# A change to a kernel

A Trainium2 kernel in Tile. Each change is traced through the code before it is run; then its result is given, and at the end why.

## The reference

~~~python
import numpy as np
import jax
import jax.numpy as jnp
def _softmax(x, axis=-1):
    return jax.nn.softmax(x, axis=axis)
def _gelu(x):
    return jax.nn.gelu(x, approximate=True)
def _silu(x):
    return jax.nn.silu(x)
def _sigmoid(x):
    return jax.nn.sigmoid(x)
def _layernorm(x, axis=-1, eps=1e-05):
    m = jnp.mean(x, axis=axis, keepdims=True)
    v = jnp.var(x, axis=axis, keepdims=True)
    return (x - m) / jnp.sqrt(v + eps)
def _scatter_add(tgt, idx, src, axis=0):
    return tgt.at[idx].add(src)
def _segment_sum(src, seg, n):
    return jax.ops.segment_sum(src, seg, n)
kernel_name = 'mk_prb_d1_jaxref_r8_fd708a'
def setup_inputs(seed: int=0):
    np.random.seed(seed)
    _w = jnp.asarray
    def _L0_attn_setup():
        import jax, jax.numpy as jnp
        import numpy as np
        N_HEADS = 16
        LOCAL_WINDOW = 64
        ROPE_BASE = 10000.0
        def _rotate_half(x):
            x1 = x[..., 0::2]
            x2 = x[..., 1::2]
            return jnp.stack((-x2, x1), axis=-1).reshape(x.shape)
        def _rope_cache(T, hd, dtype):
            half = hd // 2
            inv_freq = 1.0 / ROPE_BASE ** (jnp.arange(half, dtype=dtype) / half)
            t = jnp.arange(T, dtype=dtype)
            freqs = t[:, None] * inv_freq[None, :]
            cos = jnp.repeat(jnp.cos(freqs), 2, axis=-1)
            sin = jnp.repeat(jnp.sin(freqs), 2, axis=-1)
            return (cos, sin)
        key = jax.random.key(seed)
        k1, k2, k3, k4 = jax.random.split(key, 4)
        B, T, C = (2, 256, 128)
        x = jax.random.normal(k1, (B, T, C), dtype=jnp.float32)
        Wqkv = jax.random.normal(k2, (3 * C, C), dtype=jnp.float32) * 0.02
        Wproj = jax.random.normal(k3, (C, C), dtype=jnp.float32) * 0.02
        bproj = jax.random.normal(k4, (C,), dtype=jnp.float32) * 0.02
        return {'x': x, 'Wqkv': Wqkv, 'Wproj': Wproj, 'bproj': bproj}
    _L0_attn_in = _L0_attn_setup()
    def _L0_ffn_setup():
        import jax, jax.numpy as jnp
        import numpy as np
        NUM_EXPERTS = 8
        TOP_K = 2
        D = 128
        H = 4 * D
        B, S = (4, 256)
        key = jax.random.key(seed)
        ks = jax.random.split(key, 8)
        s = 0.02
        return {'x': jax.random.normal(ks[0], (B, S, D), dtype=jnp.float32), 'gate_w': jax.random.normal(ks[1], (NUM_EXPERTS, D), dtype=jnp.float32) * s, 'gate_b': jnp.zeros((NUM_EXPERTS,), dtype=jnp.float32), 'w1': jax.random.normal(ks[2], (NUM_EXPERTS, D, H), dtype=jnp.float32) * s, 'b1': jnp.zeros((NUM_EXPERTS, H), dtype=jnp.float32), 'w2': jax.random.normal(ks[3], (NUM_EXPERTS, H, D), dtype=jnp.float32) * s, 'b2': jnp.zeros((NUM_EXPERTS, D), dtype=jnp.float32)}
    _L0_ffn_in = _L0_ffn_setup()
    _d = {'L0_attn_x': _L0_attn_in['x'], 'L0_attn_Wqkv': _L0_attn_in['Wqkv'], 'L0_attn_Wproj': _L0_attn_in['Wproj'], 'L0_attn_bproj': _L0_attn_in['bproj'], 'L0_ffn_gate_w': _L0_ffn_in['gate_w'], 'L0_ffn_gate_b': _L0_ffn_in['gate_b'], 'L0_ffn_w1': _L0_ffn_in['w1'], 'L0_ffn_b1': _L0_ffn_in['b1'], 'L0_ffn_w2': _L0_ffn_in['w2'], 'L0_ffn_b2': _L0_ffn_in['b2']}
    _x0 = _d['L0_attn_x']
    _d['L0_attn_x'] = jax.random.normal(jax.random.fold_in(jax.random.key(seed), 1), (32, 256, 128), dtype=_x0.dtype)
    del _x0
    return _d
def reference(L0_attn_x, L0_attn_Wqkv, L0_attn_Wproj, L0_attn_bproj, L0_ffn_gate_w, L0_ffn_gate_b, L0_ffn_w1, L0_ffn_b1, L0_ffn_w2, L0_ffn_b2):
    def _L0_attn_ref(x, Wqkv, Wproj, bproj):
        import jax, jax.numpy as jnp
        import numpy as np
        N_HEADS = 16
        LOCAL_WINDOW = 64
        ROPE_BASE = 10000.0
        def _rotate_half(x):
            x1 = x[..., 0::2]
            x2 = x[..., 1::2]
            return jnp.stack((-x2, x1), axis=-1).reshape(x.shape)
        def _rope_cache(T, hd, dtype):
            half = hd // 2
            inv_freq = 1.0 / ROPE_BASE ** (jnp.arange(half, dtype=dtype) / half)
            t = jnp.arange(T, dtype=dtype)
            freqs = t[:, None] * inv_freq[None, :]
            cos = jnp.repeat(jnp.cos(freqs), 2, axis=-1)
            sin = jnp.repeat(jnp.sin(freqs), 2, axis=-1)
            return (cos, sin)
        B, T, C = x.shape
        H = N_HEADS
        hd = C // H
        qkv = (x @ Wqkv.T).reshape(B, T, 3, H, hd).transpose(2, 0, 3, 1, 4)
        q, k, v = (qkv[0], qkv[1], qkv[2])
        cos, sin = _rope_cache(T, hd, x.dtype)
        cos = cos[None, None]
        sin = sin[None, None]
        q = q * cos + _rotate_half(q) * sin
        k = k * cos + _rotate_half(k) * sin
        scale = 1.0 / jnp.sqrt(jnp.asarray(hd, dtype=x.dtype))
        scores = jnp.einsum('bhqd,bhkd->bhqk', q, k) * scale
        i = jnp.arange(T)[:, None]
        j = jnp.arange(T)[None, :]
        allow = (j <= i) & (jnp.abs(i - j) <= LOCAL_WINDOW)
        scores = jnp.where(allow[None, None], scores, jnp.asarray(-jnp.inf, dtype=x.dtype))
        attn = jax.nn.softmax(scores, axis=-1)
        y = jnp.einsum('bhqk,bhkd->bhqd', attn, v)
        y = y.transpose(0, 2, 1, 3).reshape(B, T, C)
        return y @ Wproj.T + bproj
    def _L0_ffn_ref(x, gate_w, gate_b, w1, b1, w2, b2):
        import jax, jax.numpy as jnp
        import numpy as np
        NUM_EXPERTS = 8
        TOP_K = 2
        D = 128
        H = 4 * D
        B, S = (4, 256)
        orig_shape = x.shape
        xf = x.reshape(-1, orig_shape[-1])
        gates = xf @ gate_w.T + gate_b
        weights, indices = jax.lax.top_k(gates, TOP_K)
        weights = jax.nn.softmax(weights, axis=-1)
        out = jnp.zeros_like(xf)
        for e in range(NUM_EXPERTS):
            w_e = jnp.sum(weights * (indices == e), axis=-1, keepdims=True)
            h = jax.nn.gelu(xf @ w1[e] + b1[e], approximate=False)
            out = out + w_e * (h @ w2[e] + b2[e])
        return out.reshape(orig_shape)
    x = L0_attn_x
    xn = _layernorm(x, axis=-1)
    x = x + _L0_attn_ref(xn, L0_attn_Wqkv, L0_attn_Wproj, L0_attn_bproj) + _L0_ffn_ref(xn, L0_ffn_gate_w, L0_ffn_gate_b, L0_ffn_w1, L0_ffn_b1, L0_ffn_w2, L0_ffn_b2)
    return x
_drawn_inputs = setup_inputs
def setup_inputs(seed=0):
    import zlib
    import numpy as np
    out = dict(_drawn_inputs(seed))
    spreads = {'L0_ffn_gate_b': (0.0, 0.1), 'L0_ffn_b1': (0.0, 0.48), 'L0_ffn_b2': (0.0, 0.1)}
    factors = {'L0_attn_Wqkv': 6.39, 'L0_attn_Wproj': 6.27, 'L0_attn_bproj': 2.773}
    for name, (base, spread) in spreads.items():
        noise = np.random.default_rng([zlib.crc32(name.encode()), seed]).standard_normal(out[name].shape)
        drawn = base * np.exp(spread * noise) if base else spread * noise
        out[name] = jnp.asarray(drawn.astype(out[name].dtype))
    for name, factor in factors.items():
        out[name] = (out[name] * factor).astype(out[name].dtype)
    return out
~~~

## The kernel

This version passes the check below. Parts that the changes do not touch are left out, as marked.

~~~python
import math
from contextlib import ExitStack
import numpy as np
import concourse.bass as bass
import concourse.tile as tile
from concourse import mybir
from concourse.masks import make_identity
from concourse._compat import with_exitstack
F32 = mybir.dt.float32
I32 = mybir.dt.int32
BF16 = mybir.dt.bfloat16
AF = mybir.ActivationFunctionType
ALU = mybir.AluOpType
AX = mybir.AxisListType
PSUM = bass.MemoryType.PSUM
P = 128
NH = 16
HD = 8
WIN = 64
T = 256
NE = 8
EPS = 1e-5
ROPE_BASE = 10000.0
NEG = -1.0e30
TB = 512
NT = TB // P
BT = 256
NF, NHB, NHU = 57, 21, 14
NB = NF + NHB
HT = BT // 2
ER = 8192 + HT
NI = NHB - NHU
NG = 4
HB = 64
NR = HB + 12
C_COS = 0
C_SIN = 256
C_HEAD = 512
C_MQ = 516
C_MK = 772
C_PICK = 964
C_PRE = 1220
C_TIE = 1348
C_NUM = 1356
C_BASE = 1364
C_RUN = C_BASE + NE
C_BLK = C_RUN + 17 * NE
C_AT = C_BLK + NB
C_ROW = C_AT + NB
C_VOID = C_ROW + 128
C_ALL = C_VOID + 15
ROW = 130
def constants():
    f = np.float32
    c = np.zeros((P, C_ALL), f)
    p = np.arange(P)
    e = np.arange(NE)
    c[:, C_PRE : C_PRE + P] = p[:, None] < p[None, :]
    c[:, C_TIE : C_TIE + NE] = NE - e
    c[:, C_HEAD : C_HEAD + 4] = (p % 4)[:, None] == np.arange(4)[None, :]
    c[:, C_NUM : C_NUM + NE] = e
    n = np.arange(NB)
    c[:, C_BLK : C_BLK + NB] = np.where(n < NF, n, n - NF)
    c[:, C_AT : C_AT + NB] = np.where(n < NF, BT * n, HT * (n - NF - NHU) + NE * ER)
    c[:, C_ROW : C_ROW + 128] = p[:, None] + P * np.arange(128)[None, :]
    c[:, C_BASE : C_BASE + NE] = ER * e
    c[:, C_RUN : C_RUN + 17 * NE] = np.arange(17 * NE) % 17 > 0
    c[:, C_VOID : C_VOID + 15] = 2 * 8192 + HT * np.arange(15)[None, :] + p[:, None]
    r = (p % HB)[:, None]
    k = np.arange(2 * HB)[None, :]
    ok = (k >= r) & (k <= r + WIN)
    c[:, C_MQ : C_MQ + 2 * HB] = np.where(ok & (k >= HB), f(0), f(NEG))
    c[:, C_MQ + 2 * HB : C_MQ + 4 * HB] = np.where(ok, f(0), f(NEG))
    q = np.arange(HB)[None, :]
    c[:, C_MK : C_MK + HB] = np.where(q >= r, f(0), f(NEG))
    c[:, C_MK + HB : C_MK + 2 * HB] = np.where(q <= r, f(0), f(NEG))
    c[:, C_MK + 2 * HB : C_MK + 3 * HB] = NEG
    for i in range(4):
        at = C_PICK + HB * i
        c[:HB, at : at + HB] = np.eye(HB, dtype=f)
        c[HB + 3 * i : HB + 3 * i + 3, at : at + HB] = 1
    half = HD // 2
    inv = f(1.0) / f(ROPE_BASE) ** (np.arange(half, dtype=f) / f(half))
    freq = np.arange(T, dtype=f)[None, :] * inv[p % 32 // 8][:, None]
    c[:, C_COS : C_COS + T] = np.cos(freq)
    c[:, C_SIN : C_SIN + T] = np.sin(freq) * np.where(p % 8 < 4, f(-1), f(1))[:, None]
    return c, np.zeros((P, 2 * P), f)
@with_exitstack
def tile_layer(
    ctx: ExitStack,
    tc: tile.TileContext,
    x: bass.AP,
    wqkv: bass.AP,
    wproj: bass.AP,
    bproj: bass.AP,
    gate_w: bass.AP,
    gate_b: bass.AP,
    w1: bass.AP,
    b1: bass.AP,
    w2: bass.AP,
    b2: bass.AP,
    cst: bass.AP,
    zero: bass.AP,
    out: bass.AP,
):
    nc = tc.nc
    B, _, D = x.shape
    H = w1.shape[2]
    NHC = H // P
    NU = B * T // TB
    NN = NU * NT
    GN = NN // NG
    WROW = H + NHC * D + D
    xf = x.rearrange("b t d -> (b t) d")
    of = out.rearrange("b t d -> (b t) d")
    keep = ctx.enter_context(tc.tile_pool(name="keep", bufs=1))
    def kept(name, shape, dtype=F32):
        return keep.tile(shape, dtype, tag=name, name=name)
    EN = mybir.EngineType
    ctx.enter_context(
        tc.manual_schedule(engines={EN.PE, EN.DVE, EN.Activation, EN.SP, EN.Pool})
    )
    pools = ExitStack()
    def pool(name, bufs, **kw):
        return pools.enter_context(tc.tile_pool(name=name, bufs=bufs, **kw))
    fixed, work = pool("fixed", 1), pool("work", 2)
    ps_m, ps_s = pool("ps_m", 3, space=PSUM), pool("ps_s", 1, space=PSUM)
    ps_y = pool("ps_y", 1, space=PSUM)
    early = ExitStack()
    xnp = early.enter_context(tc.tile_pool(name="xnp", bufs=1))
    small = early.enter_context(tc.tile_pool(name="small", bufs=2))
    xns = [xnp.tile([P, NT, ROW], F32, tag=f"xn{u}", name=f"xn{u}") for u in range(NU)]
    raw = ExitStack()
    rawp = raw.enter_context(tc.tile_pool(name="raw", bufs=1))
    ident = kept("ident", [P, P])
    make_identity(nc, ident)
    c = kept("c", [P, C_ALL])
    wqkv_n = rawp.tile([P, 3, D], F32, tag="wqkv_n", name="wqkv_n")
    gw_n = rawp.tile([NE, D], F32, tag="gw_n", name="gw_n")
    wproj_n = rawp.tile([P, D], F32, tag="wproj_n", name="wproj_n")
    gb = kept("gb", [P, NE])
    b1_n = kept("b1_n", [NE, H])
    b2_n = rawp.tile([NE, D], F32, tag="b2_n", name="b2_n")
    bp_n = rawp.tile([NE, D], F32, tag="bp_n", name="bp_n")
    nc.scalar.dma_start(out=gw_n, in_=gate_w)
    nc.scalar.dma_start(out=gb, in_=gate_b.partition_broadcast(P))
    nc.scalar.dma_start(out=bp_n, in_=bproj.partition_broadcast(NE))
    nc.scalar.dma_start(out=b2_n, in_=b2)
    xs = [kept(f"x{u}", [P, NT, D]) for u in range(NU)]
    def load_x(u, tiles=slice(0, NT)):
        at = u * TB
        nc.sync.dma_start(
            out=xs[u][:, tiles, :],
            in_=xf[at + tiles.start * P : at + tiles.stop * P, :].rearrange(
                "(n p) d -> p n d", p=P
            ),
        )
    load_x(0, slice(0, 2))
    nc.sync.dma_start(out=wqkv_n, in_=wqkv.rearrange("(t p) c -> p t c", p=P))
    nc.sync.dma_start(out=c[:, 0:C_MQ], in_=cst[:, 0:C_MQ])
    load_x(0, slice(2, 4))
    nc.sync.dma_start(out=c[:, C_MQ:C_PICK], in_=cst[:, C_MQ:C_PICK])
    load_x(1)
    nc.sync.dma_start(out=c[:, C_PICK:C_ALL], in_=cst[:, C_PICK:C_ALL])
    nc.sync.dma_start(out=wproj_n, in_=wproj)
    load_x(2)
    def loads_late():
        for u in range(3, NU):
            yield False
            load_x(u)
            if u == 3:
                nc.sync.dma_start(out=b1_n, in_=b1)
    xs_d = tc.dram_tile([NE * ER + NI * HT, ROW], F32, name="xs_d")
    ys_d = tc.dram_tile([2 * B * T + (NE + NI) * HT, D], F32, name="ys_d")
    w_d = tc.dram_tile([NE, P, WROW], F32, name="w_d")
    b2_d = tc.dram_tile([NE, D], F32, name="b2_d")
    cos = c[:, C_COS : C_COS + T].unsqueeze(1).to_broadcast([P, 2, T])
    sin = c[:, C_SIN : C_SIN + T].unsqueeze(1).to_broadcast([P, 2, T])
    wT = kept("wT", [P, 3, D])
    gwT = kept("gwT", [P, NE])
    wpT = kept("wpT", [P, D])
    nhalf = kept("nhalf", [P, NT])
    w_all = kept("w_all", [P, NN, NE])
    goes = kept("goes", [P, 2, NN, 2], I32)
    slot = kept("slot", [P, NN, 2], I32)
    run = kept("run", [P, NE, GN + 1])
    ends = kept("ends", [1, NE], I32)
    exps = kept("exps", [1, 2, NB], I32)
    b1_b = kept("b1_b", [P, NHC, NB])
    ones = kept("ones", [P, P])
    xnT = [kept(f"xnT{u}", [P, TB]) for u in range(NU)]
    def weights(misc):
        pw = misc("pw")
        for t in range(3):
            nc.tensor.transpose(pw[:, t * D : (t + 1) * D], wqkv_n[:, t, :], ident)
        for t in (1, 0):
            natural = pw[:, t * D : (t + 1) * D].rearrange(
                "p (i s d) -> p i d s", i=4, s=4
            )
            nc.vector.tensor_copy(
                wT[:, t, :].rearrange("p (i d s) -> p i d s", i=4, d=HD), natural
            )
        nc.vector.tensor_copy(wT[:, 2, :], pw[:, 2 * D : 3 * D])
    def weights_gates(misc):
        pw2 = misc("pw2")
        nc.tensor.matmul(pw2[:, 0:NE], lhsT=gw_n, rhs=ident[0:NE, 0:NE], start=True, stop=True)
        nc.vector.tensor_copy(gwT, pw2[:, 0:NE])
    def weights_late(misc):
        pw3 = misc("pw3")
        nc.tensor.transpose(pw3[:, 0:D], wproj_n, ident)
        nc.vector.tensor_copy(wpT, pw3[:, 0:D])
        nc.vector.tensor_add(b2_n, b2_n, bp_n)
        nc.sync.dma_start(out=b2_d[:, :], in_=b2_n)
    mq = kept("mq", [P, 2, 2 * HB], BF16)
    unit = kept("unit", [P, P], BF16)
    unit2 = kept("unit2", [P, HB], BF16)
    pick_i = kept("pick_i", [NR, 4, HB], BF16)
    own, nxt, non = (slice(C_MK + HB * n, C_MK + HB * (n + 1)) for n in range(3))
    def masks():
        nc.vector.tensor_copy(
            mq, c[:, C_MQ : C_MQ + 4 * HB].rearrange("p (n k) -> p n k", n=2)
        )
        nc.vector.tensor_copy(unit2[0:HB, :], ident[0:HB, 0:HB])
        nc.vector.tensor_copy(unit2[HB:P, :], ident[HB:P, HB:P])
    def masks_late():
        nc.vector.tensor_copy(unit, ident)
        nc.vector.tensor_copy(
            pick_i, c[0:NR, C_PICK : C_PICK + 4 * HB].rearrange("p (i k) -> p i k", i=4)
        )
    def norm(u, lo=0, hi=NT):
        tiles, nt, name = slice(lo, hi), hi - lo, f"{u}_{lo}"
        st = small.tile([P, NT, 6], F32, tag="st", name=f"st{name}")
        mv = small.tile([P, NT, 2], F32, tag="mv", name=f"mv{name}")
        for n in range(nt):
            if n % 2 == 0:
                yield True
            nc.vector.bn_stats(st[:, n, :], xs[u][:, lo + n, :])
            nc.vector.bn_aggr(mv[:, n, :], st[:, n, :])
        ve = small.tile([P, NT], F32, tag="ve", name=f"ve{name}")
        nc.vector.tensor_scalar_add(ve[:, 0:nt], mv[:, 0:nt, 1], EPS)
        rstd = small.tile([P, NT], F32, tag="rstd", name=f"rstd{name}")
        att.then(
            lambda: nc.gpsimd.tensor_tensor(rstd[:, 0:nt], ve[:, 0:nt], nhalf[:, 0:nt], ALU.pow)
        )
        yield False
        off = small.tile([P, NT], F32, tag="off", name=f"off{name}")
        nc.vector.scalar_tensor_tensor(
            off[:, 0:nt], mv[:, 0:nt, 0], -1.0, rstd[:, 0:nt], ALU.mult, ALU.mult
        )
        xn = xns[u]
        for n in range(nt):
            if n == 2 and u > 1:
                yield False
            nc.scalar.activation(
                xn[:, lo + n, 0:D], xs[u][:, lo + n, :], AF.Identity,
                bias=off[:, n : n + 1], scale=rstd[:, n : n + 1],
            )
        yield False
        pt = misc(f"pt{name}")
        for n in range(nt):
            nc.tensor.transpose(pt[:, n * P : (n + 1) * P], xn[:, lo + n, 0:D], ident)
        nc.scalar.copy(xnT[u][:, lo * P : hi * P], pt[:, 0 : nt * P])
        yield False
        pg = misc(f"pg{name}")
        for n in range(nt):
            nc.tensor.matmul(
                pg[:, n * NE : (n + 1) * NE], lhsT=xnT[u][:, (lo + n) * P : (lo + n + 1) * P],
# ... lines 268 to 274 left out
    def route(g, rt, misc):
        tiles = slice(g * GN, (g + 1) * GN)
        def temp(name, shape, dtype=F32):
            return rt.tile(shape, dtype, tag=name, name=f"{name}_{g}")
        def wide(a):
            return a.unsqueeze(2).to_broadcast([P, GN, NE])
# ... lines 281 to 321 left out
        nc.vector.tensor_tensor_scan(
            run.rearrange("p e n -> p (e n)"), c[:, C_RUN : C_RUN + NE * (GN + 1)],
            tot.rearrange("p e n -> p (e n)"), 0.0, ALU.mult, ALU.add,
        )
# ... lines 326 to 337 left out
    def blocks(rt, misc):
        yield False
        def temp(name, shape, dtype=F32):
            return rt.tile(shape, dtype, tag=name, name=name)
        after, base = run[:, :, GN], c[:, C_BASE : C_BASE + NE]
        def steps_of(name, more, size):
            n_i = temp(f"{name}_i", [P, NE], I32)
            nc.vector.scalar_tensor_tensor(n_i, after, float(more), base, ALU.add, ALU.subtract)
            nc.vector.tensor_single_scalar(
                n_i, n_i, size.bit_length() - 1, ALU.arith_shift_right
            )
            n = temp(name, [P, NE])
            nc.vector.tensor_copy(n, n_i)
            return n
# ... lines 352 to 354 left out
        def bounds(n, count):
            nc.vector.tensor_tensor_scan(
                f[:, n + 1, :], ones[:, 0:NE], count, 0.0, ALU.mult, ALU.add
            )
            nc.vector.tensor_sub(f[:, n, :], f[:, n + 1, :], count)
# ... lines 360 to 389 left out
        for n, cols in sides:
            blk = c[0:NE, C_BLK + cols.start : C_BLK + cols.stop]
            nc.vector.tensor_scalar(oh[:, cols], blk, fT[:, n : n + 1], None, ALU.is_ge)
            nc.vector.scalar_tensor_tensor(
# ... lines 394 to 417 left out
    def numbers(u, k):
        nc.gpsimd.tensor_copy(
            xns[u][:, :, D:].bitcast(I32), goes[:, k, u * NT : (u + 1) * NT, :]
        )
    def spread_tile(n, k):
        spread.append(
            nc.gpsimd.indirect_dma_start(
                out=xs_d,
                out_offset=bass.IndirectOffsetOnAxis(ap=slot[:, n, k : k + 1], axis=0),
                in_=xns[n // NT][:, n % NT, :],
                in_offset=None,
            )
        )
    def apart(transfers, name):
        transfers = [t.ins for t in transfers]
        for t in transfers:
            tc.add_to_no_dep_group(name, t)
        for t in transfers:
            tc.declare_no_dep(t, group=name, reason="rows of their own")
    class Attention:
        def __init__(self, us, pools):
            self.us = us
            self.work, self.ps_m, self.ps_y, self.ps_s, fixed = pools
            self.fixed = fixed
            self.vsts, self.kms, self.qms, self.rss = [], [], [], []
            self.qk, self.half = {}, {}
            self.seqs = {}
            self.ended = set()
            self.added = set()
            self.warmed = []
            self.later = []
            self.past = []
        def then(self, work):
            self.later.append(work)
        def flush(self):
            for work in self.later:
                work()
            self.later.clear()
        def clear(self, n):
            fixed = self.fixed
            def put(a, value):
                if n == 0:
                    nc.gpsimd.memset(a, value)
                else:
                    some = ident[:, 0:1].to_broadcast(a.shape)
                    nc.scalar.activation(a, some, AF.Identity, bias=value, scale=0.0)
            vst = fixed.tile([P, 3, 4, 2, 32], F32, tag=f"vst{n}", name=f"vst{n}")
            put(vst.rearrange("p n i o k -> p (n i o k)"), 1.0)
            self.vsts.append(vst)
            if n > 0:
                km = fixed.tile([P, 4, HB + T], F32, tag=f"km{n}", name=f"km{n}")
                put(km.rearrange("p s t -> p (s t)"), 0.0)
                self.kms.append(km)
            qm = fixed.tile([P, 4, T], F32, tag=f"qm{n}", name=f"qm{n}")
            put(qm.rearrange("p s t -> p (s t)"), 0.0)
            self.qms.append(qm)
        def masks(self, n):
# ... lines 475 to 478 left out
            for o, kinds in enumerate(((own, nxt, own, nxt), (non, own, nxt, own))):
                rs = fixed.tile([NR, 4, T], BF16, tag=f"rs{n}{o}", name=f"rs{n}{o}")
# ... lines 481 to 487 left out
        def misc(self, name, dtype=F32):
            return self.ps_m.tile(
                [P, 2048 // mybir.dt.size(dtype)], dtype, tag="misc", name=name
            )
        def project(self, u, t, halves=slice(0, 2), alone=False):
# ... lines 493 to 496 left out
            if (u, t) not in self.half:
                self.half[u, t] = [
                    self.work.tile(
                        [P, 2, T], F32, tag=("qT", "kT")[t], name=f"r{name}", bufs=2 + t
                    ),
                    self.work.tile([P, 2, T], F32, tag="rot", name=f"rot{name}"),
# ... lines 503 to 514 left out
        def sum(self, u, t, halves=slice(0, 2)):
            ra, rb = self.half[u, t]
            nc.vector.tensor_add(ra[:, halves, :], ra[:, halves, :], rb[:, halves, :])
            self.qk[u, t] = ra
        def alone(self, z, t, queues=(nc.sync,)):
            a = self.qk[z // 2, t][:, z % 2, :]
            to = (self.qms, self.kms)[t][z % 3]
            at = HB * t
            for s in range(4):
                queues[s % len(queues)].dma_start(
                    out=to[s::4, s, at : at + T], in_=a[s::4, :]
                )
        def alone_first(self):
            a = self.qk[0, 1][:, 0, :]
            for s in range(4):
                nc.scalar.activation(
                    self.kms[0][:, s, HB:], a, AF.Identity,
                    scale=c[:, C_HEAD + s : C_HEAD + s + 1],
                )
        def warm(self, n):
            self.warmed.append(n)
            ps = self.misc(f"warm{len(self.warmed)}")
            some = ident.bitcast(BF16)
            for k in range(n):
                nc.tensor.matmul(
                    ps, lhsT=some[:, 0:P], rhs=some[:, 0:P].unsqueeze(1).to_broadcast([P, 4, P]),
                    start=True, stop=True, skip_group_check=True,
                )
# ... lines 543 to 568 left out
        def high(self, z, m, ip):
            q, km = self.qk[z // 2, 0][:, z % 2, :], self.kms[z % 3]
            ps = self.ps_s.tile([P, 2, 4, P], F32, tag="sh", name=f"sh{z}_{m}{ip}")
            def masks():
                for ii in range(2):
                    half = slice(HB * ii, HB * ii + HB)
                    for h in range(2):
                        which = 0 if m == 0 and h == 0 else 1
                        nc.tensor.matmul(
                            ps[HB * h : HB * h + HB, ii, :, :],
                            lhsT=unit2[half, :],
                            rhs=mq[half, which, :].unsqueeze(1).to_broadcast([HB, 4, 2 * HB]),
                            start=True, stop=False, skip_group_check=True,
                        )
            def scores():
                for h in range(2):
                    t = 2 * m + h
                    for ii in range(2):
                        r = slice(32 * (2 * ip + ii), 32 * (2 * ip + ii) + 32)
                        nc.tensor.matmul(
                            ps[HB * h : HB * h + HB, ii, :, :],
                            lhsT=q[r, t * HB : (t + 1) * HB],
                            rhs=km[r, :, t * HB : (t + 2) * HB],
                            start=False, stop=True, skip_group_check=True,
                        )
                        yield
            def drain():
                if (m, ip) == (0, 0):
                    self.seqs[z] = dict(
                        mx=self.work.tile([P, 2, 4, 4], F32, tag="mx", name=f"mx{z}")
                    )
                mx = self.seqs[z]["mx"][:, m, 2 * ip : 2 * ip + 2, :]
                nc.vector.tensor_reduce(mx, ps, AX.X, ALU.max, negate=True)
                self.past.append(mx[0:1, 0, 0:1])
            return masks, scores, drain
        def parts(self, z):
            mx = self.seqs[z]["mx"]
            pc = self.work.tile([P, 2, 4, 4, 3], BF16, tag="pc", name=f"pc{z}")
            at = [pc[:, :, :, :, n].rearrange("p m s i -> p m i s") for n in range(3)]
            rest = self.work.tile([P, 2, 4, 4], F32, tag="rest", name=f"rest{z}")
            nc.vector.tensor_copy(at[0], mx)
            nc.vector.tensor_sub(rest, mx, at[0])
            nc.vector.tensor_copy(at[1], rest)
            nc.vector.tensor_sub(at[2], rest, at[1])
            self.seqs[z]["pc"] = pc
            self.past.append(pc[0:1, 0, 0, 0, 2:3])
# ... lines 615 to 627 left out
        def less(self, z, n, ip, tag="sl"):
            k, qm, rs = self.qk[z // 2, 1][:, z % 2, :], self.qms[z % 3], self.rss[z % 2]
            ps = self.ps_s.tile([P, 2, 4, P], F32, tag=tag, name=f"sl{z}_{n}{ip}")
            def masks():
                for ii in range(2):
                    for e in range(2):
                        nc.tensor.matmul(
                            ps[HB * e : HB * e + HB, ii, :, :],
                            lhsT=pick_i[:, 2 * ip + ii, :],
                            rhs=rs[e][:, :, n * P : (n + 1) * P],
                            start=True, stop=False, skip_group_check=True,
                        )
# ... lines 640 to 652 left out
            def drain():
                pr = self.work.tile([P, 2, 4, P], F32, tag="pr", name=f"pr{z}_{n}{ip}", bufs=3)
                nc.scalar.activation(pr, ps, AF.Exp, scale=1.0 / math.sqrt(HD))
                self.seqs[z]["pr", n, ip] = pr
            return masks, scores, drain
        def values(self, z, n):
            q = self.seqs[z]
            py = self.ps_y.tile([P, 4, P], F32, tag="y", name=f"y{z}_{n}")
# ... lines 661 to 669 left out
            if n == 0:
                q["yt"] = self.work.tile([P, 4, 8, 32], F32, tag="yt", name=f"yt{z}", bufs=1)
# ... lines 672 to 676 left out
        def divide(self, z):
            flat = self.seqs[z]["yt"].rearrange("p s n k -> p (s n k)")
            step = flat.ap[-1][0]
            def view(at, ap):
                return bass.AP(
                    tensor=flat.tensor, offset=flat.offset + at * step,
                    ap=[flat.ap[0]] + [[x * step, y] for x, y in ap],
                )
            rc = self.work.tile([P, 4, 8], F32, tag="rc", name=f"rc{z}")
            nc.vector.reciprocal(rc, view(30, [(248, 4), (32, 8)]))
            yn = self.work.tile([P, 8, 4, HD], F32, tag="yn", name=f"yn{z}", bufs=1)
# ... lines 688 to 692 left out
            yT = self.work.tile([P, T], F32, tag="yT", name=f"yT{z}")
# ... lines 694 to 710 left out
        def out(self, z):
            u, b = z // 2, z % 2
            nc.sync.dma_start(
                out=of[z * T : (z + 1) * T, :].rearrange("(n p) d -> p n d", p=P),
                in_=xs[u][:, 2 * b : 2 * b + 2, :],
            )
# ... lines 717 to 719 left out
            def live(y):
                return first <= y < stop
            def together(*works):
                works = [w for w in works if w is not None]
                for w in works:
                    w[0]()
                going = [w[1]() for w in works]
                while going:
                    going = [g for g in going if next(g, going) is not going]
                for w in reversed(works):
                    w[2]()
            def turn(z, r):
                self.now = z, r
                next(beside, None)
                self.flush()
                self.past.clear()
# ... lines 736 to 772 left out
            def single(z, n, ip):
                masks, scores, drain = self.less(z, n, ip, "sl" if ip else "sh")
                masks()
                for _ in scores():
                    pass
                drain()
# ... lines 779 to 802 left out
    att.kms.append(fixed.tile([P, 4, HB + T], F32, tag="km0", name="km0"))
# ... lines 804 to 856 left out
    def experts():
        with (
            tc.tile_pool(name="wt", bufs=5) as wt,
            tc.tile_pool(name="hid", bufs=2) as hid,
            tc.tile_pool(name="io", bufs=2) as io,
        ):
            def load(b):
# ... lines 864 to 869 left out
                x = wt.tile([P, 2, ROW], F32, tag="xg", name=f"xg{b}")[:, 0:n]
# ... lines 871 to 873 left out
                w = wt.tile([P, WROW], F32, tag="w", name=f"w{b}")
# ... lines 875 to 878 left out
            def turn(b, x):
                n = x.shape[1]
                pt = misc(f"pxg{b}")[:, 0 : n * P]
                for j in range(n):
                    nc.tensor.transpose(pt[:, j * P : (j + 1) * P], x[:, j, 0:D], ident)
                xT = io.tile([P, BT], F32, tag="xT", name=f"xgT{b}")[:, 0 : n * P]
                nc.vector.tensor_copy(xT, pt)
                at = io.tile([P, 2, 2], I32, tag="at", name=f"at{b}", bufs=4)[:, 0:n]
                nc.vector.tensor_copy(at, x[:, :, D:].bitcast(I32))
                return xT, at
            def up(b, xT, w):
                t = xT.shape[1]
                h = hid.tile([P, NHC, BT], F32, tag="h", name=f"h{b}")[:, :, 0:t]
                for k, tag in ((0, "sh"), (2, "sl")):
                    ph = ps_s.tile([P, 2, 4, P], F32, tag=tag, name=f"ph{b}_{k}").rearrange(
# ... lines 894 to 907 left out
            def down(b, h, w, at):
                m = at.shape[1]
                z = w[:, H : H + NHC * D].rearrange("p (k d) -> p k d", d=D)
                po = ps_y.tile([P, 4, P], F32, tag="y", name=f"po{b}").rearrange(
# ... lines 912 to 919 left out
                y = io.tile([P, 2, D], F32, tag="y", name=f"yg{b}", bufs=4)[:, 0:m]
# ... lines 921 to 973 left out
    def beside():
        yield from opening()
        rt = early.enter_context(tc.tile_pool(name="rt", bufs=1))
        void = rt.tile([P, NE, ROW], F32, tag="void", name="void")
        nc.gpsimd.memset(void, 0.0)
        def fill(first, n):
            at = C_VOID + first
            nc.gpsimd.tensor_copy(void[:, 0:n, D].bitcast(I32), c[:, at : at + n])
        def pack():
            for e in range(NE):
                yield False
                nc.sync.dma_start(out=w_d[e, :, 0:H], in_=w1[e])
                nc.sync.dma_start(
                    out=w_d[e, :, H : H + NHC * D].rearrange("p (k d) -> p k d", d=D),
                    in_=w2[e].rearrange("(k p) d -> p k d", p=P),
                )
                yield False
                nc.sync.dma_start(
                    out=w_d[e, :, H + NHC * D :], in_=b2_d[e : e + 1, :].to_broadcast([P, D])
                )
# ... lines 994 to 1008 left out
        def scatters():
            for g in range(NG):
                while g not in slots:
                    yield
                for n in range(2 * GN):
                    k, tile_ = n // GN, g * GN + n % GN
                    if n % NT == 0:
                        numbers(tile_ // NT, k)
                    nc.gpsimd.tensor_copy(gap, att.past[0] if n % 2 == 0 else att.past[-1])
                    spread_tile(tile_, k)
                    if n % 2:
                        yield
        going = [["norm1", second, False]]
        finished = {"norm0"}
        def begin(name, steps, urgent=False):
            entry = [name, steps, next(steps)]
            going.insert(0, entry) if urgent else going.append(entry)
        def go_on(entry):
            entry[2] = next(entry[1], None)
            if entry[2] is None:
                finished.add(entry[0])
                going.remove(entry)
# ... lines 1031 to 1040 left out
        while next(transfers, transfers) is not transfers:
# ... lines 1042 to 1052 left out
            while room > 0:
# ... lines 1054 to 1062 left out
                room -= 1
            if g < NG and all(f"norm{n}" in finished for n in range(NU // NG * (g + 1))):
                begin(f"route{g}", route(g, rt, misc), urgent=True)
                g += 1
            slots.extend(n for n in range(NG) if f"route{n}" in finished and n not in slots)
            if len(slots) == NG and not last:
                begin("blocks", blocks(rt, misc))
                last = True
# ... lines 1071 to 1081 left out
_INS = [
# ... lines 1083 to 1085 left out
_OUTS = [((32, 256, 128), "float32")]
def kernel(**inputs):
# ... lines 1088 to 1091 left out
    arrays, args = {}, []
    given = {name: np.ascontiguousarray(inputs[name]) for name in _INS}
    given["const_cols"], given["const_experts"] = constants()
    for name, a in given.items():
        arrays[f"in_{name}_dram"] = a
        args.append(
            nc.dram_tensor(
# ... lines 1099 to 1101 left out
    for i, (shape, dtype) in enumerate(_OUTS):
        dt = mybir.dt.from_np(np.dtype(dtype))
        args.append(nc.dram_tensor(f"out_{i}_dram", shape, dt, kind="ExternalOutput").ap())
    with _tile.TileContext(nc) as tc:
# ... lines 1106 to 1109 left out
~~~

## The check

Each version is built for the chip and then run in the instruction-level simulator with its race detector on. The run must end, and the outputs must be finite and agree with the reference within bounds. A version can fail by a data race, a semaphore race, a deadlock, NaN or inf, wrong values, a read of memory that it has not written, or a refusal by the build. The simulator fills memory that was never written with NaN and refuses most reads of bytes that still belong to an earlier tile. Tile gives a tile its slot at its first write; tiles of one tag take their slots in the order in which the code first writes them, while other ready work may be reordered; a deadlock over slots is found when the kernel is built. The race detector takes semaphore waits and drains, with what follows from them, as order. Queue order serves between TensorE's matmuls and transposes, except in the row-tile case below; on another engine it does not order a compute instruction's write after an earlier compute instruction's read, whatever the distance. It also counts as data races, when nothing orders them, two engines on one PSUM bank and 32-partition quadrant, reads included; two matmuls from different row tiles of one tiling mode into one bank and quadrant; and two Pool instructions in which different Q7 cores both read or both write the same 16 partitions, the cores being counted from each operand's start partition. A wait on an engine's compute instruction covers its earlier compute instructions. Most reads of SBUF or PSUM bytes last written under another tensor's name are refused, padding included.

## Change 1, to the kernel above

~~~diff
--- before.py
+++ after.py
@@ -30,7 +30,7 @@
 HT = BT // 2
 ER = 8192 + HT
 NI = NHB - NHU
-NG = 4
+NG = 2
 HB = 64
 NR = HB + 12
 C_COS = 0
@@ -43,8 +43,9 @@
 C_TIE = 1348
 C_NUM = 1356
 C_BASE = 1364
+NQ = 8192 // P // NG + 1
 C_RUN = C_BASE + NE
-C_BLK = C_RUN + 17 * NE
+C_BLK = C_RUN + NQ * NE
 C_AT = C_BLK + NB
 C_ROW = C_AT + NB
 C_VOID = C_ROW + 128
@@ -64,7 +65,7 @@
     c[:, C_AT : C_AT + NB] = np.where(n < NF, BT * n, HT * (n - NF - NHU) + NE * ER)
     c[:, C_ROW : C_ROW + 128] = p[:, None] + P * np.arange(128)[None, :]
     c[:, C_BASE : C_BASE + NE] = ER * e
-    c[:, C_RUN : C_RUN + 17 * NE] = np.arange(17 * NE) % 17 > 0
+    c[:, C_RUN : C_RUN + NQ * NE] = np.arange(NQ * NE) % NQ > 0
     c[:, C_VOID : C_VOID + 15] = 2 * 8192 + HT * np.arange(15)[None, :] + p[:, None]
     r = (p % HB)[:, None]
     k = np.arange(2 * HB)[None, :]
~~~

### Trace

1. The diff, hunk by hunk.
 - Hunk 1: `NG` goes from 4 to 2. `GN = NN // NG` follows, and with these two change `run`, the `rt` temporaries, the widths in `route`, the loop of `scatters`, and the norm gate in `beside`.
 - Hunk 2: a new `NQ`. `C_RUN` keeps its place, while `C_BLK`, `C_AT`, `C_ROW`, `C_VOID` and `C_ALL` move.
 - Hunk 3: the scan mask in `constants()` takes its width and period from `NQ`.

2. Sizes. B = 32 and T = 256, so `NU` = 8192/512 = 16 and `NN` = 64. `GN` goes from 16 to 32. `NQ = 8192 // P // NG + 1` = 64//2 + 1 = 33 = `GN + 1`. With `NG` = 4 the formula gives 17, the old literal. `P` and `NG` are defined above it, so the name resolves.

3. Does the mask still fit the scan? The scan reads `c[:, C_RUN : C_RUN + NE * (GN + 1)]`, which is 264 columns, and the mask writes `NQ * NE` = 264. Its zeros fall at 0, 33, 66, ..., 231, the start of each expert's row in `run.rearrange("p e n -> p (e n)")`. Each expert restarts at its own entry 0. Closed by `np.arange(NQ * NE) % NQ > 0`.

4. Do the moved columns overlap? `C_RUN` = 1372, `C_BLK` = 1636, `C_AT` = 1714, `C_ROW` = 1792, `C_VOID` = 1920 and `C_ALL` = 1935 (before: 1807). All readers use names. The load `c[:, C_PICK:C_ALL]` covers the new tail, and `cst` takes its shape from the array returned by `constants()`. Every column is written under `c` before use.

5. Scatter loop. For g = 0, n runs 0..63. At n = 0, k = 0 and tile 0; at n = 31, k = 0 and tile 31; at n = 32, k = 1 and tile 0; at n = 63, k = 1 and tile 31. For g = 1 the tiles are 32..63. `n % NT == 0` meets tiles 0, 4, 8, ... since 32 is a multiple of `NT`, so `numbers(tile_ // NT, k)` is issued before each unit's four spreads. `slot[:, n, k]` and `goes[:, k, ...]` stay in range, and 128 spreads are issued in total, as before.

6. Does `numbers(u, 1)` overwrite what the k = 0 DMA still reads? It writes `xns[u][:, :, D:]`, and the earlier `indirect_dma_start` reads `xns[n // NT]` under the same tile. Tile tracks that read. `apart` drops dependences only between the listed transfers, not between the Pool copy and a transfer. Closed.

7. Gate. `range(NU // NG * (g + 1))` is norms 0..7 for g = 0 and 0..15 for g = 1. A group of 32 tiles is 8 units of 4, so every gate value exists before its route. `slots.extend` and `len(slots) == NG` use the same name, so `blocks` begins after route1 and reads `run[:, :, GN]`, now entry 32, the last one.

8. Pacing. After the last route there are now 64 spreads, so 32 yields instead of 16. Can `att.past[0]` meet an empty list? `turn` calls `next(beside, None)` before `self.past.clear()`, so entries appended since the previous turn's clear serve. The printed appends are in `high` and `parts`. Turns at the tail of `run`, and how `beside` is finished, are left out. This remains a possible build failure, not shown.

9. PSUM. `misc` gives 512 fp32 columns. One `[P, GN, NE]` product is now 256 columns, and two of them are exactly 512. The matmuls of `route` are left out; nothing printed exceeds the bank.

10. SBUF, in bytes per partition.
 - `keep`, printed tiles: 86,428, with `c` at 7,740 and `run` at 1,056.
 - `fixed`: vst 9,216, km 15,360, qm 12,288, rs 8,192, together 45,056.
 - `xnp`: 16 × 2,080 = 33,280.
 - `work`, printed tags: 34,944.
 - `void`: 4,160. `small`: about 400.
 The sum is about 204,270 against about 208 KiB (by the Trainium skill on SBUF), leaving about 8,600 for any hidden `work` tags and the `rt` temporaries. Each `[P, GN, NE]` temporary grows from 512 to 1,024. Six would take 6,144, eight 8,192, with the temporaries of `blocks` besides. Their number is left out, so the total cannot be formed. This is the real risk.

11. Weighing. Mask, offsets, gate and scatter indices all follow `NG` consistently. No certain fault appears in printed lines. First in rank among possible faults is a refusal for space in `rt`, then an empty `att.past` at the tail. The riskiest new access is the scan over 264 columns, closed by `NQ` = `GN + 1`. The forecast is a narrow pass.

Verdict before the run: it passes the check (chance of passing: 54 in 100).

### Result

The version passed the check. It also gave the right result on a Trainium2 chip.

## Why change 1 passed

A near version produced NaN or inf:

~~~text
NonfiniteError: run_155 has 8704 nan elements, 26.5625%
~~~

From that version to this one:

~~~diff
--- before.py
+++ after.py
@@ -44,6 +44,7 @@
 C_NUM = 1356
 C_BASE = 1364
+NQ = 8192 // P // NG + 1
 C_RUN = C_BASE + NE
-C_BLK = C_RUN + 17 * NE
+C_BLK = C_RUN + NQ * NE
 C_AT = C_BLK + NB
 C_ROW = C_AT + NB
@@ -65,5 +66,5 @@
     c[:, C_ROW : C_ROW + 128] = p[:, None] + P * np.arange(128)[None, :]
     c[:, C_BASE : C_BASE + NE] = ER * e
-    c[:, C_RUN : C_RUN + 17 * NE] = np.arange(17 * NE) % 17 > 0
+    c[:, C_RUN : C_RUN + NQ * NE] = np.arange(NQ * NE) % NQ > 0
     c[:, C_VOID : C_VOID + 15] = 2 * 8192 + HT * np.arange(15)[None, :] + p[:, None]
     r = (p % HB)[:, None]
~~~

With `NG` = 2, `GN` is 32 and the scan in `route` reads `NE * (GN + 1)` = 264 columns of `c` from `C_RUN`. `C_BLK = C_RUN + NQ * NE` reserves exactly 264, and `np.arange(NQ * NE) % NQ > 0` puts its zeros at 0, 33, ..., 231, where each expert's row starts. The deciding rule comes from the code: the width of the mask must equal `NE * (GN + 1)` and its period `GN + 1`.

The near version keeps 17 and 136. Its scan takes the mask for 136 entries, with restarts every 17, then multiplies by the 78 `C_BLK` values and 50 of `C_AT`. The multipliers 0, 1, ..., 56 drive the running state past the fp32 maximum (34! is already about 3e38). At entry 136 + 57 = 193 the multiplier is 0 again, and inf times 0 is NaN, which then stays to entry 263.

The count agrees. Entries 193 to 263 are 71; without the three at a row's end (197, 230, 263) they are 68. 68 × 128 = 8704, and 68/256 = 26.5625%. The message thus likely reports a view such as `run[:, :, 0:GN]`; the line that reads it is not printed. The original kernel was protected by `GN + 1` = 17.

The trace in hindsight. The forecast was right. Step 3 decided it: 264 columns read, 264 written, zeros at multiples of 33. Step 4 supports it with the moved offsets, and the near run fails by just this mismatch. Steps 8, 9 and 10 rested on left-out lines: the tail of `run`, the matmuls of `route`, and the hidden `rt` tiles. Their recounted figures hold (86,428 for the printed tiles of `keep`, 34,944 for printed `work` tags, about 204,270 in all). The pass settles the space doubt and the empty `att.past` doubt for this version: neither fault is present.

To carry over. When a group count changes, check that every constant table read with the group's length has that length and period as well; a scan that runs past its mask multiplies by whatever columns follow in the same tile.
